# A change to a kernel

A Trainium2 kernel in raw Bass. Each change is traced through the code before it is run; then its result is given, and at the end why.

## The inputs

From the reference program:

~~~python
kernel_name = 'mk_recurrent_d4_jaxref_r8_a13bc9'
~~~

The reference program's inputs, by name, type and shape:

~~~text
L0_attn_x: float32 [4, 1024, 128]
L0_attn_fwd_in_proj_w: float32 [548, 128]
L0_attn_fwd_conv_w: float32 [288, 1, 4]
L0_attn_fwd_conv_b: float32 [288]
L0_attn_fwd_dt_bias: float32 [4]
L0_attn_fwd_A_log: float32 [4]
L0_attn_fwd_Dp: float32 [4]
L0_attn_fwd_norm_w: float32 [256]
L0_attn_fwd_out_proj_w: float32 [128, 256]
L0_attn_bwd_in_proj_w: float32 [548, 128]
L0_attn_bwd_conv_w: float32 [288, 1, 4]
L0_attn_bwd_conv_b: float32 [288]
L0_attn_bwd_dt_bias: float32 [4]
L0_attn_bwd_A_log: float32 [4]
L0_attn_bwd_Dp: float32 [4]
L0_attn_bwd_norm_w: float32 [256]
L0_attn_bwd_out_proj_w: float32 [128, 256]
L0_attn_layer_out_proj_w: float32 [128, 256]
L0_attn_layer_scale: float32 [128]
L0_ffn_w_fc: float32 [512, 128]
L0_ffn_b_fc: float32 [512]
L0_ffn_w_proj: float32 [128, 512]
L0_ffn_b_proj: float32 [128]
L1_attn_w_in: float32 [128, 384]
L1_attn_b_in: float32 [384]
L1_attn_w_out: float32 [128, 128]
L1_attn_b_out: float32 [128]
L1_ffn_W1: float32 [512, 128]
L1_ffn_b1: float32 [512]
L1_ffn_W2: float32 [128, 512]
L1_ffn_b2: float32 [128]
L1_ffn_scale: float32 []
L2_attn_Wqkv: float32 [128, 384]
L2_attn_bqkv: float32 [384]
L2_attn_Wproj: float32 [128, 128]
L2_attn_bproj: float32 [128]
L2_ffn_router_w: float32 [32, 128]
L2_ffn_router_bias: float32 [32]
L2_ffn_gate_w: float32 [32, 128, 128]
L2_ffn_up_w: float32 [32, 128, 128]
L2_ffn_down_w: float32 [32, 128, 128]
L2_ffn_sgate_w: float32 [512, 128]
L2_ffn_sup_w: float32 [512, 128]
L2_ffn_sdown_w: float32 [128, 512]
L3_attn_Wq: float32 [128, 128]
L3_attn_bq: float32 [128]
L3_attn_Wk: float32 [128, 128]
L3_attn_bk: float32 [128]
L3_attn_Wv: float32 [128, 128]
L3_attn_bv: float32 [128]
L3_attn_Wo: float32 [128, 128]
L3_attn_bo: float32 [128]
L3_ffn_W1: float32 [8, 128, 512]
L3_ffn_b1: float32 [8, 512]
L3_ffn_W2: float32 [8, 512, 128]
L3_ffn_b2: float32 [8, 128]
L3_ffn_Wr: float32 [128, 8]
L3_ffn_br: float32 [8]
~~~

## The kernel

This version passes the check below. Parts that the changes do not touch are left out, as marked.

~~~python
from contextlib import ExitStack, contextmanager
import math
import numpy as np
import concourse.bass as bass
from concourse import mybir
F32 = mybir.dt.float32
BF16 = mybir.dt.bfloat16
U32 = mybir.dt.uint32
ALU = mybir.AluOpType
ACT = mybir.ActivationFunctionType
X = mybir.AxisListType.X
P = 128
D = 128
BATCH, T = 4, 1024
NT = T // P
HALF = 512
# ... lines 17 to 19 left out
MH, MP, MS = 4, 64, 16
INNER = MH * MP
SLOT = 32
XB = INNER + MS
CONV = INNER + 2 * MS
HID = 512
QB = 32
QBITS = 3
EXP_MASK = 0x7F800000
ROUND = 1.5 * 2.0 ** (23 - QBITS)
NH, DH = 16, 8
GH = 4
NG = NH // GH
# ... lines 33 to 38 stand in the diff
CH = HID // P
def bcast(ap, n):
    return ap.unsqueeze(len(ap.shape)).to_broadcast([*ap.shape, n])
def build(nc, a, out):
    with ExitStack() as ctx:
        build_program(nc, a, out, ctx)
def build_program(nc, a, out, ctx):
    sems = []
    sem_scope = [ctx]
    def sem(name):
        s = sem_scope[0].enter_context(nc.semaphore(name))
        sems.append(s)
# ... lines 51 to 62 left out
    def sb(c, name, shape, dt=F32):
        return c.enter_context(nc.sbuf_tensor(name, shape, dt))
    def ps(c, name, shape, dt=F32):
        return c.enter_context(nc.psum_tensor(name, shape, dt))
    def linker(eng, s):
        n = [0]
        def link(ins):
            n[0] += 1
            ins.then_inc(s, 1)
# ... lines 72 to 83 left out
    def cols(half):
        return xT[:, half * HALF:(half + 1) * HALF]
    def tile_cols(ap, t):
        return ap[:, t * P:(t + 1) * P]
    W = {}
    load_list = []
    def weight(name, shape, dt=F32):
        W[name] = sb(ctx, "w_" + name, shape, dt)
        load_list.append((W[name], a[name]))
        return W[name]
    for name, shape in (
        ("wz", [P, 2, INNER]), ("wdt", [P, 2, SLOT]),
        ("dt_bias", [2 * SLOT, 1]), ("cb_xb", [1, 2 * XB]), ("cb_b", [MS, 2]), ("cb_c", [P, 2]),
        ("sel_head", [2 * SLOT, 2 * MH * P]), ("sel_group", [2 * SLOT, 2 * P]), ("block_mask", [P, INNER]),
# ... lines 98 to 105 left out
        ("head_mask", [P, D]), ("head_ones", [P, NH]),
# ... lines 107 to 110 left out
    weight("mask_q", [P, P], BF16)
    ident8 = sb(ctx, "ident8", [P, NT, P])
    wtap = sb(ctx, "wtap", [P, 2, TAPS, CONV])
    wtap_c = sb(ctx, "wtap_c", [P, 2, TAPS, MH * SLOT])
    wcomb = sb(ctx, "wcomb", [P, 2, 2, D])
    skip = sb(ctx, "skip", [P, 2, MH, P])
    neg_a = sb(ctx, "neg_a", [2 * SLOT, 1])
    wfc_q = sb(ctx, "wfc_q", [P, HID], BF16)
# ... lines 119 to 126 stand in the diff
        link(dve.tensor_reduce(amax, v, X, ALU.max, apply_absolute_value=True))
        link(dve.tensor_scalar(amax, amax, 2.0 ** -126, None, ALU.max))
        link(dve.tensor_scalar(fill.bitcast(U32), amax.bitcast(U32), EXP_MASK, None, ALU.bitwise_and))
        link(dve.tensor_scalar(fill, fill, ROUND, None, ALU.mult))
        link(dve.tensor_tensor(tmp.rearrange("p (g k) -> p g k", k=QB), v, bcast(fill, QB), ALU.add))
        return dve.tensor_tensor(dst.rearrange("p (g k) -> p g k", k=QB),
                                 tmp.rearrange("p (g k) -> p g k", k=QB), bcast(fill, QB), ALU.subtract)
    def prepare():
        with ExitStack() as c:
# ... lines 136 to 142 left out
            alog = sb(c, "alog", [2 * SLOT, 1])
            ea = sb(c, "ea", [2 * SLOT, 1])
# ... lines 145 to 155 left out
            psw = ps(c, "psw", [P, 2, 2, D])
            pst = ps(c, "pst", [P, 2, HID], BF16)
            psc = ps(c, "psc", [1, E3 * D])
            psb = ps(c, "psb", [P, D])
            loaded, dve_step, filled, ready, exped = (sem("p_" + n) for n in ("loaded", "dve_step", "filled", "ready", "exped"))
            evac, stored = sem("p_evac"), sem("p_stored")
# ... lines 162 to 164 left out
            with nc.Block() as block:
                @block.sync
                def _(sp):
# ... lines 168 to 173 left out
                    sp.dma_start(negc_dram.rearrange("(o e) d -> o e d", o=1), l3_negc[:]).then_inc(stored, 16)
                    sp.wait_ge(stored, 16)
# ... lines 176 to 189 left out
                def _(dve):
# ... lines 191 to 196 left out
                    for e in range(2):
                        dve.tensor_tensor(wtap[:, e], cw[:, e], wx[:, e].unsqueeze(1).to_broadcast([P, TAPS, CONV]), ALU.mult)
                        last = dve.tensor_tensor(skip[:, e], ident[:].unsqueeze(1).to_broadcast([P, MH, P]),
                                                 bcast(dp[:, e * MH:(e + 1) * MH], P), ALU.mult)
                    link(last)
                    for e in range(2):
                        for h in range(MH):
                            last = dve.tensor_copy(wtap_c[:, e, :, h * SLOT:h * SLOT + MS], wtap[:, e, :, XB:CONV])
# ... lines 205 to 220 left out
                def _(pe):
# ... lines 222 to 231 left out
                    for e in range(E3):
                        for m in range(CH):
                            pe.matmul(psc[:, e * D:(e + 1) * D], rb1[:, e, m:m + 1], w2[:, e, m], start=m == 0, stop=m == CH - 1)
                            last = pe.matmul(psb[:], rb1[:, e, m:m + 1].to_broadcast([P, P]), w2[:, e, m],
                                             start=False, stop=e == E3 - 1 and m == CH - 1)
                    last.then_inc(evac, 1)
    def layer_norm(name, reverse=None, load=None):
        with ExitStack() as c:
# ... lines 240 to 242 left out
            psx = ps(c, name + "psx", [P, T])
            step, sumsq, std, normed, turned, loaded, kept = (
                sem(name + n) for n in ("step", "sumsq", "std", "normed", "turned", "loaded", "kept"))
            total, nmean, ss, sd, rstd = (st[:, i] for i in range(5))
            with nc.Block() as block:
# ... lines 248 to 268 left out
                def _(act):
# ... lines 270 to 272 left out
                    act.copy(xT, psx[:]).then_inc(kept, 1)
# ... lines 274 to 359 left out
    def scan_direction(d, src, dt_tok, da_z, da_first, s_dir):
        n = f"m{d}_"
        with ExitStack() as c:
# ... lines 363 to 391 left out
            with nc.Block() as block:
                @block.tensor
                def _(pe):
                    for i, (kind, k, _) in enumerate(jobs):
                        if i >= len(ring):
                            pe.wait_ge(*freed[i - len(ring)])
                        slot = ring[i % len(ring)]
# ... lines 399 to 424 left out
                    def scores(t):
# ... lines 426 to 430 left out
                        slot = ring[t % len(ring)]
# ... lines 432 to 470 left out
                def _(act):
                    for i, (kind, k, who) in enumerate(jobs):
# ... lines 473 to 475 left out
                        slot = ring[i % len(ring)]
                        flat = slot[:].rearrange("p a b -> p (a b)")
                        if kind == "first":
                            ins = act.copy(e_sb[:], flat)
                        elif kind == "b":
                            ins = act.activation(bT[:], flat[0:MS], ACT.Silu, bias=W["cb_b"][:, d:d + 1])
                        elif kind == "c":
                            ins = act.activation(cT[:], flat, ACT.Silu, bias=W["cb_c"][:, d:d + 1])
                        elif kind == "z":
                            ins = act.activation(zs[:, k], flat, ACT.Silu)
                        else:
                            ins = act.activation(xb[:, 2 * k:2 * k + 2], slot[:, :, 0:XB], ACT.Silu)
                        ins.then_inc(evac, 1)
# ... lines 489 to 491 left out
                def _(dve):
# ... lines 493 to 507 left out
                    for t in range(NT):
                        slot = ring[t % len(ring)]
# ... lines 510 to 514 left out
                        if t == 0:
                            dve.tensor_tensor(state[:, 0], slot[:, 0, P:P + INNER], W["block_mask"][:], ALU.mult).then_inc(st_s, 1)
# ... lines 517 to 531 left out
                def _(pool):
# ... lines 533 to 545 left out
                    for t in range(NT):
                        last = pool.tensor_tensor(bw[:, t, :, 0:MS], xb[:, t, INNER:XB].unsqueeze(1).to_broadcast([P, MH, MS]),
# ... lines 548 to 554 left out
    def quantised_ffn():
        with ExitStack() as c:
# ... lines 557 to 568 left out
            psq = ps(c, "f0_psq", [P, T], BF16)
            psh = ps(c, "f0_psh", [P, 2, HID])
            pst = ps(c, "f0_pst", [P, 2, 2 * HID], BF16)
            pso = ps(c, "f0_pso", [P, NT, D])
# ... lines 573 to 575 left out
            with nc.Block() as block:
# ... lines 577 to 636 left out
                def _(act):
                    act.wait_ge(turned, 1)
                    act.copy(xqT[:], psq[:]).then_inc(xq_s, 1)
                    for t in range(NT + 2):
# ... lines 641 to 645 left out
                        if t >= 2:
                            act.wait_ge(hturned, t - 1)
                            if t >= 4:
                                act.wait_ge(out_s, t - 3)
                            act.copy(hqT[:, t % 2], pst[:, t % 2, 0:HID]).then_inc(hqT_s, 1)
                    act.wait_ge(out_s, NT)
                    act.activation(gate[:], pso[:], ACT.Silu).then_inc(gate_s, 1)
    def attention(layer):
        alibi = layer == 1
        n = f"a{layer}_"
# ... lines 656 to 666 stand in the diff
                parts = [sb(c, n + f"parts{i}", [P, PARTS, T], BF16) for i in range(2)]
                ring = [ps(c, f"{n}qring{i}", [P, 2, HALF]) for i in range(4)]
                made, v_out, formed, step, cut, rest, stored = (
                    sem(n + s) for s in ("made", "v_out", "formed", "step", "cut", "rest", "stored"))
                jobs = [0, 1, "v"] if alibi else [0, 3, 1, 4, "v"]
                with nc.Block() as block:
                    @block.tensor
                    def _(pe):
                        for i, job in enumerate(jobs):
                            slot = ring[i % 4]
                            if i >= 4:
                                pe.wait_ge(formed, 1)
                            if job == "v":
                                for t in range(NT):
                                    to = slot[:, t // 4, (t % 4) * P:(t % 4 + 1) * P]
                                    pe.matmul(to, tile_cols(xT, t), wqkv[:, 2 * D:3 * D], start=True, stop=False)
                                    last = pe.matmul(to, ones_row[:], bv[:], start=False, stop=True)
                            else:
                                for k in range(2):
                                    last = pe.matmul(slot[:, k], wqkv[:, job * D:(job + 1) * D], cols(k), start=True, stop=True)
                            last.then_inc(made, 1)
                    @block.vector
                    def _(dve):
                        link = linker(dve, step)
                        for i in range(2):
                            if alibi:
# ... lines 693 to 706 left out
                    def _(act):
                        for i in range(2):
                            act.wait_ge(formed, i + 1)
                            act.copy(parts[i][:, 0], f[i][:]).then_inc(cut, 1)
                            act.wait_ge(rest, 2 * i + 1)
                            act.copy(parts[i][:, 1], g[i][:]).then_inc(cut, 1)
                        act.wait_ge(made, len(jobs))
                        v = ring[(len(jobs) - 1) % 4]
                        act.copy(v_aug[:, :, :, 0:DH], v[:].rearrange("p a (t h e) -> p (a t) h e", t=NT // 2, h=NH)).then_inc(v_out, 1)
                    @block.gpsimd
# ... lines 717 to 722 stand in the diff
                            pool.wait_ge(cut, 2 * i + 2)
                            pool.tensor_tensor(parts[i][:, 2], g[i][:], parts[i][:, 1], ALU.subtract).then_inc(rest, 1)
                    @block.sync
# ... lines 726 to 738 stand in the diff
                mparts = sb(c, n + "mparts", [P, PARTS, GH * NT], BF16)
# ... lines 740 to 748 stand in the diff
                ring_made, ring_freed, m_ready, st_made, exped, pv_done, o_made, o_evac, step = (
                    sem(n + s) for s in ("ring_made", "ring_freed", "m_ready", "st_made", "exped", "pv_done",
                                         "o_made", "o_evac", "astep"))
                def max_events(g):
                    ev = [("max", g, h, qi, piece) for qi in range(NT) for piece in range(1 + qi // 4) for h in range(GH)]
                    return ev + [("turn_max", g)]
                order = max_events(0)
                for g in range(NG):
# ... lines 757 to 773 stand in the diff
                    order.remove(("turn_out", g, 1))
                    at = order.index(("scores", g + 1, 0, 2, 0))
                    order.insert(at, ("turn_out", g, 1))
                ring_kinds = ("max", "turn_max", "turn_out")
                ring_order = [e for e in order if e[0] in ring_kinds]
                ring_at = {e: i for i, e in enumerate(ring_order)}
                score_at = {e: i for i, e in enumerate(e for e in order if e[0] == "scores")}
                value_at = {e: i for i, e in enumerate(e for e in order if e[0] == "values")}
                def span(ch, j):
                    return max(0, j * P - ch * HALF)
                with nc.Block() as block:
                    @block.sync
                    def _(sp):
                        def load(g):
# ... lines 788 to 804 stand in the diff
                            sp.wait_ge(m_stored[g], 16)
                            sp.dma_start(qa[g % NQ][max_rows:rows].rearrange("s h t -> s (h t)"),
                                         m_parts_dram[g % 2].rearrange("(s r) t -> s (r t)", s=PARTS)).then_inc(m_loaded[g], 16)
                        for g in range(min(NQ, NG)):
                            load(g)
                        for g in range(NG):
                            load_max(g)
                            if NQ <= g + 2 < NG:
# ... lines 813 to 834 stand in the diff
                            elif kind == "turn_max":
                                pe.wait_ge(m_ready, g + 1)
                                pe.transpose(slot[:].bitcast(BF16)[0:PARTS * GH * NT, 0:P],
                                             mparts[:].rearrange("p s r -> p (s r)"), identb[:]).then_inc(ring_made, 1)
                            elif kind == "scores":
                                _, _, ch, j, pair = e
                                s = score_at[e]
                                if (ch, j, pair) == (0, 0, 0):
# ... lines 843 to 845 left out
                                lo = span(ch, j)
                                diag = j >= 4 * ch
                                for k in range(2):
                                    h = 2 * pair + k
                                    to = sring[s % 2][:, k]
                                    ins = pe.matmul(to[:, lo:HALF], ka[g % NQ][:, h, j * P:(j + 1) * P],
                                                    qa[g % NQ][:, h, ch * HALF + lo:(ch + 1) * HALF], start=True, stop=not diag)
                                    if diag:
                                        ins = pe.matmul(to[:, lo:lo + P], identb[:], W["mask_t"][:], start=False, stop=True)
                                ins.then_inc(st_made, 1)
                            elif kind == "values":
                                _, _, ch, j = e
# ... lines 858 to 868 stand in the diff
                            else:
                                _, _, ch = e
                                chunk = 2 * g + ch
                                pe.wait_ge(o_evac, chunk + 1)
                                for k in range(4):
                                    ins = pe.transpose(slot[:, k * P:(k + 1) * P], osb[:, chunk % 2, k * P:(k + 1) * P], ident[:])
                                ins.then_inc(ring_made, 1)
                    @block.scalar
                    def _(act):
                        for e in order:
                            if e[0] == "scores":
                                _, g, ch, j, pair = e
                                s = score_at[e]
                                v = value_at[("values", g, ch, j)]
                                act.wait_ge(st_made, s + 1)
                                if pair == 0 and v >= NP_:
                                    act.wait_ge(pv_done, v - NP_ + 1)
                                lo = span(ch, j)
                                act.activation(prob[:, v % NP_, 2 * pair:2 * pair + 2, lo:HALF], sring[s % 2][:, :, lo:HALF],
                                               ACT.Exp).then_inc(exped, 1)
                            elif e[0] == "values" and e[3] == 4 * e[2] + 3:
                                chunk = 2 * e[1] + e[2]
# ... lines 891 to 903 stand in the diff
                                _, _, h, qi, piece = e
                                width = min((qi + 1) * P, (piece + 1) * HALF) - piece * HALF
                                dve.tensor_reduce(mpart[:, g % 2, h, qi, piece:piece + 1], slot[:, 0:width], X, ALU.max).then_inc(ring_freed, 1)
                                if (h, qi, piece) == (GH - 1, NT - 1, 1):
                                    dve.wait_ge(ring_freed, r + 1)
                                    neg, rest = mneg[:, 0], mneg[:, 1]
                                    link(dve.tensor_reduce(neg, mpart[:, g % 2].rearrange("p h q s -> p (h q) s"), X, ALU.max))
# ... lines 911 to 915 left out
                            elif e[0] == "turn_max":
                                dve.tensor_copy(mT[:, g % 2], slot[:].bitcast(BF16)[0:PARTS * GH * NT, 0:P]).then_inc(ring_freed, 1)
                            else:
                                ch = e[2]
                                o = slot[:].rearrange("p (b h s) -> p b h s", b=4, h=GH)
                                link(dve.reciprocal(rden[:, ch], o[:, :, :, DH]))
                                dve.tensor_tensor(att[:, 4 * ch:4 * ch + 4, g * GH * DH:(g + 1) * GH * DH].rearrange("p b (h e) -> p b h e", h=GH),
                                                  o[:, :, :, 0:DH], bcast(rden[:, ch], DH), ALU.mult).then_inc(ring_freed, 1)
            project_out(n, att, W[f"l{layer}_wo"], W[f"l{layer}_bo"])
    def project_out(n, att, wo, bo):
        with ExitStack() as c:
            attT = sb(c, n + "attT", [P, T])
            ps1 = ps(c, n + "po_turn", [P, T])
            ps2 = ps(c, n + "po_out", [P, NT, D])
            turned, kept, done, stored = (sem(n + "po_" + s) for s in ("turned", "kept", "done", "stored"))
            with nc.Block() as block:
                @block.tensor
                def _(pe):
                    for t in range(NT):
                        ins = pe.transpose(ps1[:, t * P:(t + 1) * P], att[:, t], ident[:])
                    ins.then_inc(turned, 1)
                    pe.wait_ge(kept, 1)
                    for t in range(NT):
                        pe.matmul(ps2[:, t], attT[:, t * P:(t + 1) * P], wo[:], start=True, stop=False)
                        ins = pe.matmul(ps2[:, t], ones_row[:], bo[:], start=False, stop=True)
                    ins.then_inc(done, 1)
                @block.scalar
                def _(act):
                    act.wait_ge(turned, 1)
                    act.copy(attT[:], ps1[:]).then_inc(kept, 1)
                    act.wait_ge(done, 1)
                    act.copy(s_att[:], ps2[:]).then_inc(stored, 1)
    def lora_ffn():
        with ExitStack() as c:
            rows = sb(c, "f1_rows", [1, 16, D])
# ... lines 951 to 956 left out
            psw = ps(c, "f1_psw", [P, 2, HID])
            psh = [ps(c, f"f1_psh{i}", [P, T]) for i in range(2)]
            pso = ps(c, "f1_pso", [P, NT, D])
            loaded, scaled, outer, w_s, up, gelu_s, out_s, gate_s, step = (
                sem("f1_" + n) for n in ("loaded", "scaled", "outer", "w_s", "up", "gelu_s", "out_s", "gate_s", "step"))
            with nc.Block() as block:
                @block.sync
                def _(sp):
                    sp.dma_start(rows[:], xn[1:17, 0:1]).then_inc(loaded, 16)
                @block.vector
                def _(dve):
                    link = linker(dve, step)
                    dve.wait_ge(loaded, 16)
                    dve.tensor_scalar(even[:], rows[:, 0:16:2], W["l1_scale"][:], None, ALU.mult).then_inc(scaled, 1)
# ... lines 971 to 977 left out
                def _(pe):
                    pe.wait_ge(scaled, 1)
                    for e in range(4):
                        pe.matmul(psw[:, 0, e * P:(e + 1) * P], rows[:, 2 * e + 1], even[:, e], start=True, stop=True)
                    for r in range(CH):
                        for e in range(4):
                            ins = pe.matmul(psw[:, 1, r * P + e * 32:r * P + (e + 1) * 32], rows[:, 9 + 2 * e], even[:, 4 + e, r:D:CH],
                                            start=True, stop=True)
                    ins.then_inc(outer, 1)
                    pe.wait_ge(w_s, 2)
                    for m in range(CH):
                        if m >= 2:
                            pe.wait_ge(gelu_s, m - 1)
                        for k in range(2):
                            ins = pe.matmul(psh[m % 2][:, k * HALF:(k + 1) * HALF], w1[:, m * P:(m + 1) * P], cols(k), start=True, stop=True)
                        ins.then_inc(up, 1)
                    pe.wait_ge(gelu_s, CH)
                    for t in range(NT):
                        pe.matmul(pso[:, t], ones_row[:], W["l1_b2"][:], start=True, stop=False)
                        for m in range(CH):
                            ins = pe.matmul(pso[:, t], hT[:, m, t * P:(t + 1) * P], w2[:, m], start=False, stop=m == CH - 1)
                    ins.then_inc(out_s, 1)
# ... lines 1000 to 1013 left out
    def first_max(dve, link, probs, rank, n_e, eq, top, hot):
        rank_b = rank[:].unsqueeze(1).to_broadcast([P, NT, n_e])
# ... lines 1016 to 1020 left out
    def route(n, router, rbias, rank, n_e, finish):
        with ExitStack() as c:
# ... lines 1023 to 1030 left out
            with nc.Block() as block:
                @block.tensor
                def _(pe):
                    for t in range(NT):
                        pe.matmul(psl[:, t], tile_cols(xT, t), router[:], start=True, stop=False)
                        ins = pe.matmul(psl[:, t], ones_row[:], rbias[:], start=False, stop=True)
                    ins.then_inc(made, 1)
# ... lines 1038 to 1047 left out
    def topk_experts():
        n = "e2_"
        NE = E2 + SHARED
        with ExitStack() as c0:
# ... lines 1052 to 1068 left out
            with ExitStack() as c:
# ... lines 1070 to 1072 left out
                part = sb(c, n + "part", [P, 2, 4, D])
                acc = sb(c, n + "acc", [P, NT, D])
# ... lines 1075 to 1086 left out
                with nc.Block() as block:
# ... lines 1088 to 1097 left out
                    def _(pe):
                        def down(s, k):
                            wait(pe, h_ready, s + 1)
                            wait(pe, dn_freed, s - 1)
                            for t in range(4):
                                ins = pe.matmul(psd[k % 2][:, t], h[:, k % 2, t * P:(t + 1) * P], w[(k // 2) % 2][:, 2], start=True, stop=True)
                            ins.then_inc(dn_made, 1)
                        def steps(it):
# ... lines 1106 to 1120 left out
                    def _(act):
                        def steps(it):
# ... lines 1123 to 1131 left out
                        act.activation(acc[:], acc[:], ACT.Silu).then_inc(gate_s, 1)
                    @block.vector
                    def _(dve):
                        def weigh(s, e, k):
# ... lines 1136 to 1139 left out
                            dve.tensor_tensor(part[:, k % 2], psd[k % 2][:], bcast(wt, D), ALU.mult).then_inc(dn_freed, 1)
                        def steps(it):
# ... lines 1142 to 1155 left out
                    def _(pool):
                        def steps(it):
# ... lines 1158 to 1164 left out
                        pool.memset(acc[:], 0.0).then_inc(zeroed, 1)
# ... lines 1166 to 1169 left out
    def linear_attention():
        n = "a3_"
        with ExitStack() as c0:
            att = sb(c0, n + "att", [P, NT, D])
            with ExitStack() as c:
# ... lines 1175 to 1187 left out
                with nc.Block() as block:
# ... lines 1189 to 1192 left out
                    def _(pe):
# ... lines 1194 to 1201 left out
                        for t in range(NT):
                            ins = pe.matmul(pskv[:], qk[:, t, D:2 * D], v[:, t], start=t == 0, stop=t == NT - 1)
                        ins.then_inc(kv_s, 1)
                        for t in range(NT):
                            ins = pe.transpose(psq[:, t * P:(t + 1) * P], qk[:, t, 0:D], ident[:])
                        ins.then_inc(turned, 1)
                        pe.wait_ge(kvb_s, 1)
                        pe.wait_ge(kept, 1)
                        for p2 in range(NT // 2):
                            if p2 >= 2:
                                pe.wait_ge(y_out, p2 - 1)
                            for k in range(2):
                                t = 2 * p2 + k
                                ins = pe.matmul(psy[p2 % 2][:, k, 0:D + NH], qT[:, t * P:(t + 1) * P], kv[:], start=True, stop=True)
                            ins.then_inc(y_s, 1)
                    @block.vector
                    def _(dve):
# ... lines 1219 to 1228 left out
                        for p2 in range(NT // 2):
                            dve.wait_ge(y_s, p2 + 1)
# ... lines 1231 to 1238 left out
                    def _(act):
                        for t in range(NT):
                            act.wait_ge(freed, t + 1)
                            act.copy(v[:, t, 0:D], ring[t % 2][:, 2 * D:3 * D]).then_inc(v_out, 1)
# ... lines 1243 to 1245 left out
                        act.copy(qT[:], psq[:]).then_inc(kept, 1)
            project_out(n, att, W["l3_wo"], W["l3_bo"])
    def top1_experts(x_out):
        n = "e3_"
        with ExitStack() as c0:
# ... lines 1251 to 1255 left out
            with ExitStack() as c:
# ... lines 1257 to 1260 left out
                part = sb(c, n + "part", [P, 2, 4, D])
                acc = sb(c, n + "acc", [P, NT, D])
# ... lines 1263 to 1266 left out
                up_made, relu_s, dn_made, dn_freed, summed, zeroed, gate_s, step, stored, updated = (
                    sem(n + s) for s in ("up_made", "relu_s", "dn_made", "dn_freed", "summed", "zeroed", "gate_s", "step", "stored", "updated"))
# ... lines 1269 to 1274 left out
                with nc.Block() as block:
                    @block.sync
                    def _(sp):
# ... lines 1278 to 1288 left out
                        sp.dma_start(x_out, x[:]).then_inc(stored, 16)
                        sp.wait_ge(stored, 16)
                    @block.tensor
                    def _(pe):
                        def down(s, k):
                            wait(pe, relu_s, (s + 1) * CH)
                            wait(pe, dn_freed, s - 1)
                            for t in range(4):
                                pe.matmul(psd[k % 2][:, t], ones_row[:], negc[(k // 2) % 2][:],
                                          start=True, stop=False)
                                for m in range(CH):
                                    ins = pe.matmul(psd[k % 2][:, t], h[:, k % 2, m, t * P:(t + 1) * P], w2[(k // 2) % 2][:, m],
                                                    start=False, stop=m == CH - 1)
                            ins.then_inc(dn_made, 1)
                        def steps(it):
# ... lines 1304 to 1313 left out
                        steps(0)
                        with pe.Fori(1, ITERS) as it:
                            steps(it)
                        down(LAST - 1, PER - 1)
                    @block.scalar
                    def _(act):
                        def steps(it):
# ... lines 1321 to 1328 left out
                        steps(0)
                        with act.Fori(1, ITERS) as it:
                            steps(it)
                        act.wait_ge(summed, LAST)
                        act.activation(acc[:], acc[:], ACT.Silu).then_inc(gate_s, 1)
                    @block.vector
                    def _(dve):
                        def weigh(s, e, k):
# ... lines 1337 to 1340 left out
                            dve.tensor_tensor(part[:, k % 2], psd[k % 2][:], bcast(wt, D), ALU.mult).then_inc(dn_freed, 1)
                        def steps(it):
                            for k in range(PER):
                                weigh(it * PER + k, it * 2 + k // 2, k)
                        steps(0)
                        with dve.Fori(1, ITERS) as it:
                            steps(it)
                        dve.wait_ge(gate_s, 1)
                        gate_steps(dve, linker(dve, step), acc, prod).then_inc(updated, 1)
                    @block.gpsimd
                    def _(pool):
                        def steps(it):
                            for k in range(PER):
# ... lines 1354 to 1357 left out
                                pool.tensor_tensor(acc[:, 4 * half:4 * half + 4], acc[:, 4 * half:4 * half + 4], part[:, k % 2], ALU.add
                                                   ).then_inc(summed, 1)
                        pool.tensor_copy(acc[:], l3_base[:].unsqueeze(1).to_broadcast([P, NT, D])).then_inc(zeroed, 1)
                        pool.wait_ge(zeroed, 1)
                        steps(0)
                        with pool.Fori(1, ITERS) as it:
                            steps(it)
# ... lines 1365 to 1382 left out
def constants():
    f4, bf = np.float32, mybir.dt.np(BF16)
    c = {"ident": np.eye(P, dtype=f4)}
    sel_head = np.zeros((2 * SLOT, 2, MH, P), f4)
    sel_group = np.zeros((2 * SLOT, 2, MH, SLOT), f4)
    block = np.zeros((MH, SLOT, MH, MP), f4)
    for h in range(MH):
        block[h, :, h] = 1
        for d in range(2):
            sel_head[d * SLOT + h, d, h] = 1
            sel_group[d * SLOT + h, d, h] = 1
    c["sel_head"], c["sel_group"] = sel_head.reshape(2 * SLOT, -1), sel_group.reshape(2 * SLOT, -1)
    c["block_mask"] = block.reshape(P, INNER)
    at = np.arange(P)
    c["mask_q"] = np.where(at[None, :] > at[:, None], NEG, 0.0).astype(bf)
    c["mask_t"] = np.where(at[:, None] > at[None, :], NEG, 0.0).astype(bf)
    start = 2 ** (-2 ** (-(math.log2(NH) - 3)))
    bias = (np.array([start * start ** i for i in range(NH)], f4)[:, None] * np.arange(T, dtype=f4)).astype(f4)
    parts = []
    for _ in range(PARTS):
# ... lines 1403 to 1409 stand in the diff
    c["rope_cos"] = np.tile(np.repeat(np.cos(angle), 2, axis=1).T, (NH, 1)).astype(f4)
    c["rope_sin"] = np.tile((np.repeat(np.sin(angle), 2, axis=1) * np.tile(sign, DH // 2)).T, (NH, 1)).astype(f4)
    c["head_mask"] = (at[:, None] // DH == at[None, :] // DH).astype(f4)
    c["head_ones"] = (at[:, None] // DH == np.arange(NH)[None, :]).astype(f4)
    for n in (E2, E3):
        c[f"rank{n}"] = np.tile(np.arange(n, 0, -1, dtype=f4), (P, 1))
    return c
def layouts(i):
    f4 = np.float32
    both = ("fwd", "bwd")
    def m(name):
        return [np.asarray(i[f"L0_attn_{d}_{name}"]) for d in both]
    def pad(v, n):
        w = np.zeros((n, *v.shape[1:]), f4)
# ... lines 1424 to 1429 left out
    a["wdt"] = np.stack([pad(w[:, INNER + CONV:].T, SLOT).T for w in proj], 1)
# ... lines 1431 to 1434 left out
    a["cb_c"] = np.stack([np.tile(pad(v[XB:], SLOT), MH) for v in conv_b], 1)
    a["dt_bias"] = np.concatenate([pad(v, SLOT) for v in m("dt_bias")])[:, None]
    a["alog"] = np.concatenate([pad(v, SLOT) for v in m("A_log")])[:, None]
# ... lines 1438 to 1477 left out
def kernel(**inputs):
# ... lines 1479 to 1484 left out
    aps = {k: nc.dram_tensor("in_" + k, v.shape, mybir.dt.from_np(v.dtype), kind="ExternalInput").ap() for k, v in host.items()}
    out = nc.dram_tensor("out", (BATCH, T, D), F32, kind="ExternalOutput").ap()
# ... lines 1487 to 1489 left out
~~~

## The check

Each version is built for the chip and then run in the instruction-level simulator with its race detector on. The run must end, and the outputs must be finite and agree with the reference within bounds. A version can fail by a data race, a semaphore race, a deadlock, NaN or inf, wrong values, a read of memory that it has not written, or a refusal by the build. The simulator fills memory that was never written with NaN and refuses most reads of bytes that still belong to an earlier tile. The race detector takes semaphore waits and drains, with what follows from them, as order. Queue order serves between TensorE's matmuls and transposes, except in the row-tile case below; on another engine it does not order a compute instruction's write after an earlier compute instruction's read, whatever the distance. It also counts as data races, when nothing orders them, two engines on one PSUM bank and 32-partition quadrant, reads included; two matmuls from different row tiles of one tiling mode into one bank and quadrant; and two Pool instructions in which different Q7 cores both read or both write the same 16 partitions, the cores being counted from each operand's start partition. A wait on an engine's compute instruction covers its earlier compute instructions. Most reads of SBUF or PSUM bytes last written under another tensor's name are refused, padding included.

## Change 1, to the kernel above

~~~diff
--- before.py
+++ after.py
@@ -33,6 +33,7 @@
 PARTS = 3
 PAIRS = PARTS * PARTS
 QK_ROWS = PAIRS * DH
+QK_PAD = 96
 NEG = -1.0e30
 E2, TOPK, SHARED = 32, 4, 4
 E3 = 8
@@ -119,8 +120,8 @@
     wpr_q = sb(ctx, "wpr_q", [P, CH, D], BF16)
     l3_base = sb(ctx, "l3_base", [P, D])
     negc_dram = nc.dram_tensor("negc_dram", [E3, D], F32, kind="Internal").ap()
-    q_parts_dram = nc.dram_tensor("q_parts_dram", [PARTS, P, T], BF16, kind="Internal").ap()
-    k_parts_dram = nc.dram_tensor("k_parts_dram", [PARTS, P, T], BF16, kind="Internal").ap()
+    q_parts_dram = nc.dram_tensor("q_parts_dram", [PARTS, DH, NH, T], BF16, kind="Internal").ap()
+    k_parts_dram = nc.dram_tensor("k_parts_dram", [PARTS, DH, NH, T], BF16, kind="Internal").ap()
     m_parts_dram = nc.dram_tensor("m_parts_dram", [2, PARTS * GH * NT, P], BF16, kind="Internal").ap()
     def quantise(dve, link, src, amax, fill, tmp, dst):
         v = src.rearrange("p (g k) -> p g k", k=QB)
@@ -656,11 +657,14 @@
         rope = not alibi
         max_rows = QK_ROWS + (PARTS if alibi else 0)
         rows = max_rows + PARTS
+        NQ = 3
         scale = 1.0 / math.sqrt(DH)
         wqkv, bv = W[f"l{layer}_wqkv"], W[f"l{layer}_bv"]
         with ExitStack() as c0:
             att = sb(c0, n + "att", [P, NT, D])
             v_aug = sb(c0, n + "v_aug", [P, NT, NH, SLOT])
+            qa = [sb(c0, f"{n}qa{i}", [QK_PAD, GH, T], BF16) for i in range(NQ)]
+            ka = [sb(c0, f"{n}ka{i}", [QK_PAD, GH, T], BF16) for i in range(NQ)]
             with ExitStack() as c:
                 f = [sb(c, n + f"f{i}", [P, T]) for i in range(2)]
                 g = [sb(c, n + f"g{i}", [P, T]) for i in range(2)]
@@ -717,6 +721,8 @@
                     def _(pool):
                         pool.memset(v_aug[:, :, :, DH + 1:], 0.0)
                         pool.memset(v_aug[:, :, :, DH:DH + 1], 1.0)
+                        for buf in qa + ka:
+                            pool.memset(buf[:].rearrange("r h t -> r (h t)").bitcast(F32), 0.0)
                         for i in range(2):
                             pool.wait_ge(cut, 2 * i + 1)
                             pool.tensor_tensor(g[i][:], f[i][:], parts[i][:, 0], ALU.subtract).then_inc(rest, 1)
@@ -726,13 +732,12 @@
                     def _(sp):
                         for i, dram in enumerate((q_parts_dram, k_parts_dram)):
                             sp.wait_ge(rest, 2 * i + 2)
-                            sp.dma_start(dram.rearrange("s p t -> p s t"), parts[i][:]).then_inc(stored, 16)
-                        sp.wait_ge(stored, 32)
+                            for s in range(PARTS):
+                                sp.dma_start(dram[s].rearrange("e h t -> h e t"), parts[i][:, s]).then_inc(stored, 16)
+                        sp.wait_ge(stored, 2 * PARTS * 16)
             with ExitStack() as c:
-                NQ = 3
-                qa = [sb(c, f"{n}qa{i}", [rows, GH, T], BF16) for i in range(NQ)]
-                ka = [sb(c, f"{n}ka{i}", [rows, GH, T], BF16) for i in range(NQ)]
                 NP_ = 3
+                NR = 3
                 prob = sb(c, n + "prob", [P, NP_, GH, HALF])
                 mpart = sb(c, n + "mpart", [P, 2, GH, NT, 2])
                 mneg = sb(c, n + "mneg", [P, 2, GH * NT])
@@ -740,9 +745,9 @@
                 mT = sb(c, n + "mT", [PARTS * GH * NT, 2, P], BF16)
                 osb = sb(c, n + "osb", [P, 2, HALF])
                 rden = sb(c, n + "rden", [P, 2, NT // 2, GH])
-                qring = [ps(c, f"{n}mx{i}", [P, HALF]) for i in range(2)]
+                qring = [ps(c, f"{n}mx{i}", [P, HALF]) for i in range(NR)]
                 sring = [ps(c, f"{n}st{i}", [P, 2, HALF]) for i in range(2)]
-                acc = [ps(c, f"{n}acc{i}", [P, HALF]) for i in range(2)]
+                acc = ps(c, f"{n}acc", [P, HALF])
                 qk_loaded = [sem(f"{n}qk_loaded{i}") for i in range(NG)]
                 m_stored = [sem(f"{n}m_stored{i}") for i in range(NG)]
                 m_loaded = [sem(f"{n}m_loaded{i}") for i in range(NG)]
@@ -757,17 +762,17 @@
                     ahead = max_events(g + 1) if g + 1 < NG else []
                     key_steps = [(ch, j) for ch in range(2) for j in range(4 * ch + 4)]
                     total, done = len(ahead), 0
+                    steps = 2 * len(key_steps)
                     for s, (ch, j) in enumerate(key_steps):
-                        order += [("scores", g, ch, j, pair) for pair in range(2)]
-                        goal = min(total, -(-total * (s + 1) // (len(key_steps) - 2)))
-                        order += ahead[done:goal]
-                        done = goal
+                        for pair in range(2):
+                            order.append(("scores", g, ch, j, pair))
+                            goal = min(total, -(-total * (2 * s + pair + 1) // (steps - 4)))
+                            order += ahead[done:goal]
+                            done = goal
                         if s:
                             order.append(("values", g, *key_steps[s - 1]))
-                        if s and key_steps[s - 1] == (0, 3):
-                            late = ("turn_out", g, 0)
                         if s == 6:
-                            order.append(late)
+                            order.append(("turn_out", g, 0))
                     order += [("values", g, *key_steps[-1])]
                     order.append(("turn_out", g, 1))
                 for g in range(NG - 1):
@@ -788,17 +793,17 @@
                             if g >= NQ:
                                 sp.wait_ge(exped, 24 * (g - NQ + 1))
                             i = g % NQ
-                            hs = slice(g * GH * DH, (g + 1) * GH * DH)
+                            hs = slice(g * GH, (g + 1) * GH)
                             for p1 in range(PARTS):
-                                for p2 in range(PARTS):
-                                    r = (p1 * PARTS + p2) * DH
-                                    for buf, dram, part in ((qa, q_parts_dram, p1), (ka, k_parts_dram, p2)):
-                                        sp.dma_start(buf[i][r:r + DH], dram[part, hs].rearrange("(h e) t -> e h t", e=DH)
-                                                     ).then_inc(qk_loaded[g], 16)
+                                r = slice(p1 * PARTS * DH, (p1 + 1) * PARTS * DH)
+                                for buf, parts in ((qa, q_parts_dram[p1:p1 + 1, :, hs].to_broadcast([PARTS, DH, GH, T])),
+                                                   (ka, k_parts_dram[:, :, hs])):
+                                    sp.dma_start(buf[i][r], parts).then_inc(qk_loaded[g], 16)
                             if alibi:
                                 sp.dma_start(qa[i][QK_ROWS:max_rows], a["ones_rows"]).then_inc(qk_loaded[g], 16)
                                 sp.dma_start(ka[i][QK_ROWS:max_rows], a["alibi"][:, g * GH:(g + 1) * GH]).then_inc(qk_loaded[g], 16)
                             sp.dma_start(ka[i][max_rows:rows], a["ones_rows"]).then_inc(qk_loaded[g], 16)
+                            sp.dma_start(qa[i][max_rows:rows], a["zero_rows"]).then_inc(qk_loaded[g], 16)
                         def load_max(g):
                             sp.wait_ge(ring_freed, ring_at[("turn_max", g)] + 1)
                             sp.dma_start(m_parts_dram[g % 2], mT[:, g % 2]).then_inc(m_stored[g], 16)
@@ -813,22 +818,22 @@
                                 load(g + 2)
                     @block.tensor
                     def _(pe):
-                        n_qk = 2 * PAIRS + (3 if alibi else 1)
+                        n_qk = 2 * PARTS + (4 if alibi else 2)
                         for e in order:
                             kind, g = e[0], e[1]
                             if kind in ring_kinds:
                                 r = ring_at[e]
-                                slot = qring[r % 2]
-                                if r >= 2:
-                                    pe.wait_ge(ring_freed, r - 1)
+                                slot = qring[r % NR]
+                                if r >= NR:
+                                    pe.wait_ge(ring_freed, r - NR + 1)
                             if kind == "max":
                                 _, _, h, qi, piece = e
                                 if (h, qi, piece) == (0, 0, 0):
                                     pe.wait_ge(qk_loaded[g], 16 * n_qk)
                                 lo, hi = piece * HALF, min((qi + 1) * P, (piece + 1) * HALF)
                                 last_piece = piece == qi // 4
-                                ins = pe.matmul(slot[:, 0:hi - lo], qa[g % NQ][0:max_rows, h, qi * P:(qi + 1) * P],
-                                                ka[g % NQ][0:max_rows, h, lo:hi], start=True, stop=not last_piece)
+                                ins = pe.matmul(slot[:, 0:hi - lo], qa[g % NQ][:, h, qi * P:(qi + 1) * P],
+                                                ka[g % NQ][:, h, lo:hi], start=True, stop=not last_piece)
                                 if last_piece:
                                     ins = pe.matmul(slot[:, qi * P - lo:hi - lo], identb[:], W["mask_q"][:], start=False, stop=True)
                                 ins.then_inc(ring_made, 1)
@@ -858,11 +863,11 @@
                                 v = value_at[e]
                                 chunk = 2 * g + ch
                                 pe.wait_ge(exped, 2 * (v + 1))
-                                if j == 0 and chunk >= 2:
-                                    pe.wait_ge(o_evac, chunk - 1)
+                                if j == 0 and chunk:
+                                    pe.wait_ge(o_evac, chunk)
                                 lo = span(ch, j)
                                 for h in range(GH):
-                                    ins = pe.matmul(acc[chunk % 2][h * SLOT:(h + 1) * SLOT, lo:HALF], v_aug[:, j, g * GH + h],
+                                    ins = pe.matmul(acc[h * SLOT:(h + 1) * SLOT, lo:HALF], v_aug[:, j, g * GH + h],
                                                     prob[:, v % NP_, h, lo:HALF], start=j == 0, stop=j == 4 * ch + 3,
                                                     skip_group_check=True)
                                 ins.then_inc(pv_done, 1)
@@ -891,13 +896,13 @@
                                 act.wait_ge(pv_done, value_at[e] + 1)
                                 if chunk >= 2:
                                     act.wait_ge(ring_made, ring_at[("turn_out", (chunk - 2) // 2, chunk % 2)] + 1)
-                                act.copy(osb[:, chunk % 2], acc[chunk % 2][:]).then_inc(o_evac, 1)
+                                act.copy(osb[:, chunk % 2], acc[:]).then_inc(o_evac, 1)
                     @block.vector
                     def _(dve):
                         link = linker(dve, step)
                         link(dve.memset(mpart[:], -3.0e38))
                         for r, e in enumerate(ring_order):
-                            slot = qring[r % 2]
+                            slot = qring[r % NR]
                             g = e[1]
                             dve.wait_ge(ring_made, r + 1)
                             if e[0] == "max":
@@ -1403,7 +1408,7 @@
         parts.append(bias.astype(bf))
         bias = bias - parts[-1].astype(f4)
     c["alibi"] = np.stack(parts)
-    c["ones_rows"] = np.ones((PARTS, GH, T), bf)
+    c["ones_rows"], c["zero_rows"] = np.ones((PARTS, GH, T), bf), np.zeros((PARTS, GH, T), bf)
     freq = (1.0 / f4(10000.0) ** (np.arange(0, DH, 2, dtype=f4) / f4(DH))).astype(f4)
     angle = (np.arange(T, dtype=f4)[:, None] * freq).astype(f4)
     sign = np.array([-1, 1], f4)
~~~

### Trace

1. The hunks, in order.
- `QK_PAD = 96`.
- `q_parts_dram` and `k_parts_dram` become `[3, 8, 16, 1024]`.
- `qa` and `ka` move to `c0`, three each, `[96, 4, 1024]` bf16.
- Pool gets six memsets of `qa + ka`.
- The stores become one DMA per part, and `stored` is waited at 96.
- `NR = 3`: `qring` has three banks and `acc` one.
- `order` interleaves the `ahead` events after each pair.
- `load(g)` issues six part DMAs and one `zero_rows` DMA.
- `n_qk`, the PE ring index, and the max matmuls over all 96 rows.
- `values` waits `o_evac >= chunk`, and ACT copies the single `acc`.
- DVE uses `qring[r % NR]`.
- `constants()` gains `zero_rows`.

2. Space. PSUM holds `qring` 3 banks, `sring` 2 × 2 banks and `acc` 1 bank, which is 8 of 8. In SBUF the six buffers take 6 × 8 KiB = 48 KiB per partition. The first block adds `f`, `g` and `parts`, 16 + 12 = 28 KiB. The second block already held the 48 KiB beside `prob` (24 KiB), `osb` (4 KiB) and smaller tensors. The peak of `attention` does not rise.

3. The memsets. Each is an fp32 view `[96, 2048]` in SBUF from partition 0, legal for Pool. Cores 0 to 5 take the same partitions as in the neighbouring `v_aug` memsets and subtracts, which also start at partition 0, so no two cores meet. The memsets carry no increment, so what orders them before the loads? The later Pool subtracts increment `rest`, and SP runs `sp.wait_ge(rest, 2 * i + 2)`, up to 4. That wait covers the earlier Pool instructions, and SP issues the loads afterwards. PE reads the pad rows only after `qk_loaded[g]`, which follows from those loads. The view keeps the tensor's name. How earlier tenants of these bytes are fenced lies in code that is left out.

4. The stores. Partition `p = h * 8 + e` of `parts[i][:, s]` goes to `dram[s].rearrange("e h t -> h e t")`. In element order partition 0 is (h0, e0), partition 9 is (h1, e1) and partition 127 is (h15, e7), so the layout is right. Parts 0 and 1 come from ACT and reach SP through `cut` and then `rest`. Six DMAs give 96, equal to `2 * PARTS * 16`, and only the full count is waited.

5. The loads. For `p1 = 0, 1, 2` the rows are 0:24, 24:48 and 48:72. Row `24 * p1 + 8 * p2 + e` of `qa` gets q part `p1`, repeated three times by the broadcast. The same row of `ka` gets k part `p2`. This is the old `r = (p1 * PARTS + p2) * DH`. Both sides have 24 × 4 × 1024 elements. The Trainium skill, "DMA: Bandwidth & Descriptors", allows a repeating source and warns against an SBUF-side pattern whose later dim steps partitions. As written, `buf[i][r]` and `parts[i][:, s]` step partitions in dim 0 only. How the builder pairs a `[24, 4, 1024]` side with a `[3, 8, 4, 1024]` side, the Trainium skill does not say; this stays an open risk, not a printed fault.

6. The count `n_qk`. With alibi there are 6 + 2 + 1 + 1 = 10 DMAs, and `2 * 3 + 4 = 10`. With rope there are 6 + 1 + 1 = 8, and `2 * 3 + 2 = 8`. The waits at 160 and 128 are full counts. `zero_rows` comes from `constants()` beside `ones_rows` with the same shape; the lines that pass it to `a` are left out.

7. The wider max matmuls. With alibi `max_rows = 75` and `rows = 78`; with rope 72 and 75. In rows `max_rows:rows`, `qa` is 0 and `ka` is 1. Above `rows` both are 0 from the memsets, and no DMA writes there. The extra products are 0, so maxima and scores keep their values. All operands start at partition 0, so no second row tile appears.

8. The max matmuls now read the rows that `load_max(g)` overwrites. Can that DMA overtake them? It follows `sp.wait_ge(ring_freed, ring_at[("turn_max", g)] + 1)`. DVE increments that after `dve.wait_ge(ring_made, r + 1)`, which covers every max matmul of `g`, since `turn_max` is last in `max_events(g)`. The same chain passes through `qk_loaded[g]`, so the zero write lands before the maxima are written over it.

9. Reuse of buffer 0 by `load(3)`. The new zero DMA overwrites the maxima of group 0 in `qa[0]`. `sp.wait_ge(exped, 24)` follows the 24 exps of group 0, each after `st_made`, so all score reads are done. The order against the `load_max(0)` write runs through the wait under `(ch, j, pair) == (0, 0, 0)`, whose lines are left out.

10. The ring. For `r = 0, 1, 2` there is no wait and the slots are 0, 1, 2. For `r = 3` the slot is 0 and the wait is `ring_freed >= 1`, the release of event 0. For `r = 48`, `turn_max` of group 0, the slot is 0 and the wait is 46, the release of event 45, also slot 0. DVE increments once per event and uses the same `r % NR`. PE can run two events ahead of DVE, always in other banks.

11. The order. `ahead` has 12 × 4 + 1 = 49 events and the divisor is 24 − 4 = 20. The goals are 3 at (s0, pair 0), 5 at (s0, pair 1), 47 at (s9, pair 0) and 49 at (s9, pair 1). So `turn_max` of `g + 1` falls in step 9, before the scores of `g + 1`. For `g = 3` the total is 0. `("turn_out", g, 0)` is appended at `s == 6` as before, and its `o_evac` comes from `values (0, 3)` at step 4. The scores keep their relative order, so `exped >= 2 * (v + 1)` still matches.

12. The single `acc`. The copy of chunk `c` brings `o_evac` to `c + 1`, and chunk `c` opens with `pe.wait_ge(o_evac, chunk)`. Chunk 1 waits for 1, chunk 4 for 4 and chunk 7 for 7, each the copy of the chunk before. ACT copies only after `pv_done` reaches the last `values` of the chunk, so PE and ACT are never on the bank together. At `j == 0`, `lo = 0` and `start=True`, and each head writes its own quadrant over all 512 columns, so no stale sum survives.

13. Does the tighter wait form a cycle? The copy for chunk 1 has no `ring_made` wait. The copy for chunk 3 needs `("turn_out", 0, 1)`, which sits before `("scores", 1, 0, 2, 0)`, far ahead of `values (2, 0, 0)`, which waits for that copy. The copy for chunk 2 needs `("turn_out", 0, 0)` from group 0. Every ACT wait names a PE event earlier in `order` than the PE event that waits on it. On SP, `load_max(1)`, `load(3)` and `load_max(2)` wait on step 9 of group 0, the end of group 0 and step 9 of group 1, in rising order. PE needs `load(3)` only in group 2.

14. Weighing. The counts, row layouts, bank total and ring indices all agree, and no printed line yields a fault. The riskiest new access is the `load_max(g)` DMA into `qa[g % NQ][max_rows:rows]` against the widened max matmuls, closed by `sp.wait_ge(ring_freed, ring_at[("turn_max", g)] + 1)`. The remaining doubt is a build refusal of the differently shaped DMA sides in steps 4 and 5. The version is expected to pass.

Verdict before the run: it passes the check (chance of passing: 80 in 100).

### Result

The version passed the check.

## Why change 1 passed

A near version failed with a data race:

~~~text
RaceCondition: Serialization hazard (Pool instruction with Q7 core 4 writing SBUF partitions 64-79 then Pool instruction with Q7 core 0 writing SBUF partitions 64-79): the earlier instruction is Pool instruction #76 and engine Pool is only synchronized with Pool instructions through #74 when the current instruction issues; two Q7 cores both reading, or both writing, the same 16 SBUF partitions at the same time can corrupt data and hang the Pool engine (seen on trn2 hardware). Make the Pool engine wait for the earlier instruction's completion before it issues the current one.
Earlier instruction:
[cut]
~~~

From that version to this one:

~~~diff
--- before.py
+++ after.py
@@ -723,5 +723,5 @@
                         pool.memset(v_aug[:, :, :, DH:DH + 1], 1.0)
                         for buf in qa + ka:
-                            pool.memset(buf[2 * SLOT:QK_PAD].rearrange("r h t -> r (h t)").bitcast(F32), 0.0)
+                            pool.memset(buf[:].rearrange("r h t -> r (h t)").bitcast(F32), 0.0)
                         for i in range(2):
                             pool.wait_ge(cut, 2 * i + 1)
~~~

The easiest place to break was the six new Pool memsets, issued right after `pool.memset(v_aug[:, :, :, DH:DH + 1], 1.0)` with no wait between. The rule comes from the check and the message: two Pool instructions with nothing ordering them may not have different Q7 cores write the same 16 partitions, cores being counted from each operand's start partition.

The near version cleared only `buf[2 * SLOT:QK_PAD]`, partitions 64 to 95, so core 0 wrote 64-79. A `v_aug` memset spans 128 partitions from 0, so core 4 writes 64-79. That is the pair of cores in the message. Instruction #76 is likely the second `v_aug` memset, which stands in both versions.

This version clears `buf[:]`, partitions 0 to 95, so cores 0 to 5 keep the partitions they have in the `v_aug` memsets and the subtracts. `sp.wait_ge(rest, 2 * i + 2)` then orders the memsets before the loads.

The Trainium skill, "GPSIMD Engine Reference", states that consecutive Pool instructions are no barrier between cores. Neither version on the chip: not run.

The trace in hindsight. Step 3 decided it, by finding that the memsets start at partition 0 like their Pool neighbours and are covered by `rest`. Step 14 ranked the `load_max(g)` DMA as riskiest, while the near version broke at the memsets.

Step 3 (fencing of earlier tenants), step 6 (`zero_rows` reaching `a`) and step 9 (the wait under `(ch, j, pair) == (0, 0, 0)`) rested on left-out lines. Step 5 left the pairing of differently shaped DMA sides open. The pass settles these for the build and the simulator: the DMAs were accepted, no race was reported and the values agreed.

To carry over. When a Pool instruction is added next to other Pool instructions with no wait between them, compare the start partitions of their operands. If the starts differ, the partitions overlap and both operands are read or both are written, the check counts different Q7 cores on the same 16 partitions, even for different tensors.
